# A change to a kernel

A Trainium2 kernel in raw Bass. Each change is traced through the code before it is run; then its result is given, and at the end why.

## The inputs

From the reference program:

~~~python
kernel_name = 'mk_flamingo_gated_d2_seqx_r4_4bfe82'
~~~

The reference program's inputs, by name, type and shape:

~~~text
x: float32 [4, 1024, 256]
ctx_1024: float32 [4, 77, 256]
mask_BxS2_bf0: bool [4, 77]
g_xattn: float32 [2]
g_ffn: float32 [2]
L0_xattn_Wq_c: float32 [256, 256]
L0_xattn_bq_c: float32 [256]
L0_xattn_Wk_s: float32 [256, 256]
L0_xattn_bk_s: float32 [256]
L0_xattn_Wv_s: float32 [256, 256]
L0_xattn_bv_s: float32 [256]
L0_xattn_Wq_s: float32 [256, 256]
L0_xattn_bq_s: float32 [256]
L0_xattn_Wk_c: float32 [256, 256]
L0_xattn_bk_c: float32 [256]
L0_xattn_Wv_c: float32 [256, 256]
L0_xattn_bv_c: float32 [256]
L0_xattn_Wg: float32 [256, 512]
L0_xattn_bg: float32 [256]
L0_ffn_Wr: float32 [256, 8]
L0_ffn_Wi: float32 [8, 256, 256]
L0_ffn_Wo: float32 [8, 256, 256]
L1_xattn_W: float32 [256, 256]
L1_xattn_b: float32 [256]
L1_ffn_w1_w: float32 [1024, 256]
L1_ffn_w1_s: float32 [1024]
L1_ffn_w2_w: float32 [1024, 256]
L1_ffn_w2_s: float32 [1024]
L1_ffn_h1_w: float32 [1024, 1024]
L1_ffn_h1_s: float32 [1024]
L1_ffn_h2_w: float32 [1024, 1024]
L1_ffn_h2_s: float32 [1024]
L1_ffn_w3_w: float32 [256, 1024]
L1_ffn_w3_s: float32 [256]
~~~

## The kernel

This version passes the check below. Parts that the changes do not touch are left out, as marked.

~~~python
from contextlib import ExitStack
import numpy as np
import concourse.bass as bass
from concourse import mybir
F32 = mybir.dt.float32
F32R = mybir.dt.float32r
BF16 = mybir.dt.bfloat16
I32 = mybir.dt.int32
U8 = mybir.dt.uint8
U16 = mybir.dt.uint16
ALU = mybir.AluOpType
ACT = mybir.ActivationFunctionType
X = mybir.AxisListType.X
P = 128
B, S, D, L = 4, 1024, 256, 77
KC = D // P
JT = S // P
NT = B * JT
G = 4
NG = NT // G
GN = G * P
E = 8
HID = 1024
HC = HID // P
BL = B * L
NW = (2 * KC + 2 * HC) * HID + HC * D
SLICE = 2048
REST_SLICES = (NW - HC * HID) // SLICE
NCHECK = NW // SLICE
# ... lines 30 to 33 left out
LP = 96
# ... lines 35 to 41 stand in the diff
def program(nc, d):
    ctx = ExitStack()
    with ctx:
# ... lines 45 to 47 left out
        cursor = {k: v[0] for k, v in room.items()}
        bytes_of = {U8: 1, U16: 2, BF16: 2}
        def place(region, name, shape, dt=F32, at=None):
# ... lines 51 to 56 left out
        def sem(name):
            return ctx.enter_context(nc.semaphore(name))
# ... lines 59 to 71 left out
        sc1 = place("small", "mlp_scales", [P, 4, HC])
        sc3 = place("small", "mlp_out_scale", [P, D])
        nmc = place("small", "neg_max_c", [P, G])
        ric = place("small", "inv_sum_c", [P, G])
        onec = place("small", "ones_column", [P, 1])
# ... lines 77 to 82 stand in the diff
        wi = place("weights", "expert_in", [P, KC, E, D])
        wo_at = cursor["weights"]
# ... lines 85 to 88 left out
        VVh = place("weights", "values_and_gate_high", [LP, B, 2 * D], F32R,
                    at=cursor["weights"] - 2 * KC * BL * 4 + B * 2 * D * 4)
# ... lines 91 to 110 left out
        n_h2, n_rest = HC * HID, NW - HC * HID
# ... lines 112 to 115 left out
        mlp_f, mlp_r, at = {}, {}, 0
# ... lines 117 to 122 left out
        assert n_h2 * 4 <= wi_at - h2_at and n_rest % SLICE == 0 and n_h2 % SLICE == 0
        wk = room["work"][0]
# ... lines 125 to 133 stand in the diff
        ctxr = place("work", "context", [L, B, D])
        VT = place("work", "values_T", [P, KC, BL])
        P2T = place("work", "probs_back_T", [P, JT, L], at=cursor["work"] - KC * BL * 4)
        A1 = place("work", "score_map", [P, KC, BL])
# ... lines 138 to 147 stand in the diff
        vf = place("work", "values_and_gate", [L, 2, 2 * D])
        SSf = place("work", "sub2char_and_gate", [L, 2 * D], at=cursor["work"] - 4 * D * 4)
        cursor["work"] += 2 * D * 4
        c1f = place("work", "score_bias", [2, BL], at=cursor["work"] - 4 * D * 4)
        c1h = place("work", "score_bias_high", [2, BL], F32R)
# ... lines 153 to 160 stand in the diff
        lgT = place("work", "logits_T", [E, GN])
# ... lines 162 to 170 left out
        rie = place("work", "expert_inv", [P, G])
# ... lines 172 to 202 stand in the diff
        cols_in = sem("bias_columns_loaded")
# ... lines 204 to 206 left out
        aw3_in = sem("other_weights_loaded")
# ... lines 208 to 211 left out
        rest_in = sem("mlp_rest_loaded")
# ... lines 213 to 217 left out
        zero_ready = sem("zero_rows_ready")
# ... lines 219 to 240 left out
        tp = sem("x_transposed_in_psum")
        xT_r = sem("x_transposed_saved")
        xupd = sem("x_updated")
# ... lines 244 to 271 left out
        lg_r = sem("router_exponent_ready")
        ee_r = sem("router_exp_ready")
        y_ps = sem("expert_outputs_in_psum")
        y_free = sem("expert_bank_free")
# ... lines 276 to 282 left out
        pt_ps = sem("probs_c_T_in_psum")
        pt_r = sem("probs_c_T_saved")
        o_ps = sem("attended_in_psum")
        yb_r = sem("context_projected_copied")
        tpc = sem("x_transposed_c_in_psum")
        xnc_r = sem("x_normalised_c_ready")
        xTc_r = sem("x_transposed_c_saved")
        xupc = sem("x_updated_c")
        stats_c = sem("ln_stats_c_ready")
        inv_c = sem("ln_rstd_c_ready")
# ... lines 293 to 298 left out
        fl_r = sem("flag_ready")
        d1_ps = sem("mlp_first_in_psum")
        sil_r = sem("silu_ready")
        h_r = sem("gated_hidden_ready")
        d2_ps = sem("mlp_hidden_in_psum")
        g_r = sem("gelu_ready")
# ... lines 305 to 310 stand in the diff
            return rows[:, ROWS.index(name), :]
        def wa(name):
            return aw[:, AW.index(name)]
        def of(t, i, *rest):
            return t[:, bass.ds(i, 1)].rearrange("p o c -> p (o c)")
        class Steps:
# ... lines 317 to 326 left out
            def enter(self, i, per):
                self.first = self.start + self.n
                self.start, self.n, self.per = self.first + i * per, 0, per
            def leave(self, passes):
                assert self.n == self.per, (self.n, self.per)
# ... lines 332 to 339 stand in the diff
        @block.sync
        def _(sp):
            sp.dma_start(ctxT[:], d["ctxT"]).then_inc(ctx_in, 16)
# ... lines 343 to 357 left out
                load_x(b)
# ... lines 359 to 365 stand in the diff
                sp.dma_start(h2_part[:].rearrange("p (k c) -> p k c", k=rows_k),
                             d["h2"][:, i * rows_k:(i + 1) * rows_k, :]).then_inc(part_in, 16)
                if i == 0:
                    for n in REST:
                        sp.dma_start(mlp_f[n], d[n]).then_inc(rest_in, 16)
            sp.wait_ge(y_ps, 4 * NT)
            sp.dma_start(mlp_f["h2"], d["h2"]).then_inc(h2_in, 16)
            with sp.Fori(0, NG) as n:
                sp.wait_ge(xupd, XUPD_A + G + n * G)
# ... lines 375 to 377 left out
            sp.wait_ge(out_done, 16 * NG)
# ... lines 379 to 381 left out
        def _(pe):
            mm = pe.matmul
            def transposes(src, slot, done):
                for k in range(KC):
                    last = pe.transpose(ps[:, slot, k * P:(k + 1) * P], src[:, k * P:(k + 1) * P], ident[:])
                last.then_inc(done, 1)
# ... lines 388 to 394 stand in the diff
                for m in range(KC):
# ... lines 396 to 508 left out
            def a_sum(b, j):
# ... lines 510 to 524 left out
                first, second = sum_banks(b, j)
# ... lines 526 to 530 left out
                mm(ps[:, second, 0:D], IT[:, t], SSh[:, b % 2, 0:D], start=True, stop=False)
# ... lines 532 to 540 stand in the diff
            pe.wait_ge(proj_v, 4)
# ... lines 542 to 549 stand in the diff
            a_back_scores(0)
            a_scores(0, 0)
            values(2)
# ... lines 553 to 559 stand in the diff
            a_pool(0, 0)
# ... lines 561 to 572 left out
            for c in range(1, B):
# ... lines 574 to 591 left out
                a_sum(c - 1, 7)
# ... lines 593 to 601 stand in the diff
                    transposes(xn[:, s * G + j, :], j % 2, tp)
            def b_route_T(g, s):
                pe.wait_ge(xT_r, NT + G + G * g)
                n = 0
                for k in range(KC):
                    for a, c in ((xTh, wrh), (xTl, wrh), (xTh, wrl)):
# ... lines 608 to 618 stand in the diff
            def b_experts(g, s, i):
                j, pair = pair_of(i)
                pe.wait_ge(y_free, 1 + i + 4 * G * g)
                n = 0
                for k in range(KC):
                    for a, c in ((xTh, wexp_h), (xTh, wexp_l), (xTl, wexp_h)):
                        last = mm(ps[:, 4 + i % 4, :], a[:, s, k, j * P:(j + 1) * P],
                                  c[:, k, pair * 2 * D:(pair + 1) * 2 * D],
# ... lines 627 to 645 stand in the diff
                pe.wait_ge(yb_r, b + 1)
                pe.wait_ge(xp_r, 2 * c + 2)
                for k in range(KC):
                    last = mm(ps[0:L, 2, :], yTb[:, k, :], xpT[:, k, :], start=(k == 0), stop=(k == KC - 1))
                last.then_inc(sc_ps, 1)
            def c_scores(c):
                pe.wait_ge(sc_s, c + 1)
                for j in range(G):
                    last = pe.transpose(ps[:, 3, j * L:(j + 1) * L], scT[:, j * P:(j + 1) * P], ident[0:L, 0:L])
                last.then_inc(sb_ps, 1)
            def c_probs_T(c):
                pe.wait_ge(ec_r, G * c + G)
# ... lines 658 to 706 stand in the diff
                    xT, ha, hb = (xdT_h, xdT_l), (ha_h, ha_l), (hb_h, hb_l)
# ... lines 708 to 715 left out
                def turn(n):
                    for j in range(G):
                        pe.wait_ge(xn_r, 2 * NT + 1 + j + G * n)
                        pe.wait_ge(xT_r, 2 * NT - 1 + j + G * n)
                        transposes(xd[:, j, :], j % 2, tp)
                def hidden_ready(n, layer, k):
                    if short:
                        pe.wait_ge(lo_r, 3 * HC * n + HC * layer + k + 1)
                    elif layer == 0:
# ... lines 725 to 752 stand in the diff
                        for c in range(HC):
# ... lines 754 to 756 left out
                            for k in range(HC):
                                if c == 0:
# ... lines 759 to 769 stand in the diff
                                hidden_ready(n, 2, k)
# ... lines 771 to 782 stand in the diff
                stage_d(True)
            with pe.Else():
                pe.wait_ge(again_in, 16 * (len(REST) + 1))
                stage_d(False)
        @block.scalar
# ... lines 788 to 793 stand in the diff
            def context_projected():
                for m in range(KC):
                    act.wait_ge(proj, 7 + m)
                    act.activation(ypT[:, m, :], ps[:, m, 0:BL], ACT.Relu, bias=col("b1", m)).then_inc(proj_s, 1)
            def values_high(b):
                act.wait_ge(val_v, 2 * b + 2)
                act.activation(VVh[0:L, b, :], vf[:, b % 2, :], ACT.Copy).then_inc(vh_r, 1)
# ... lines 801 to 903 left out
            def rest_slice(i, before):
                part = slice(i * SLICE, (i + 1) * SLICE) if isinstance(i, int) else bass.ds(i * SLICE, SLICE)
                examine(rest_raw[:, part], i, before)
                act.activation(rest_round[:, part], rest_raw[:, part], ACT.Copy).then_inc(rd_r, 1)
            def h2_slice(i, before):
                act.wait_ge(part_in, 16 * i + 16)
                examine(h2_part[:], REST_SLICES + i, before)
            def b_high(g, s, tiles):
                for j in tiles:
                    act.wait_ge(tp, NT + 1 + j + G * g)
                    act.activation(xTh[:, s, :, j * P:(j + 1) * P],
                                   ps[:, j % 2, 0:D].rearrange("p (k c) -> p k c", k=KC), ACT.Copy
                                   ).then_inc(xh_r, 1)
            def b_logits(g):
                act.wait_ge(rt_ps, g + 1)
                act.activation(lgT[:], ps[0:E, 0, :], ACT.Copy).then_inc(rt_s, 1)
            def b_exp(g):
                act.wait_ge(lg_r, g + 1)
                act.activation(pex[:], lsub[:], ACT.Exp).then_inc(ee_r, 1)
            def c_turn(c):
# ... lines 924 to 930 stand in the diff
                    act.activation(xpT[:, m, :], ps[:, 2 + m, :], ACT.Relu, bias=col("b1", m)).then_inc(xp_r, 1)
            def c_scores_T(c, b):
                act.wait_ge(sc_ps, c + 1)
                act.wait_ge(yb_r, b + 1)
                act.activation(scT[:], ps[0:L, 2, :], ACT.Identity, bias=mcolb[:, 0:1]).then_inc(sc_s, 1)
            def c_exp(c):
                act.wait_ge(mc_r, c + 1)
                for j in range(G):
                    act.activation(EC[:, j, :], ps[:, 3, j * L:(j + 1) * L], ACT.Exp, bias=nmc[:, j:j + 1],
# ... lines 940 to 961 stand in the diff
            b_high(1, 1, (2, 3))
# ... lines 963 to 966 left out
# ... lines 967 to 989 stand in the diff
                        act.wait_ge(tp, 2 * NT + 1 + j + G * n)
# ... lines 991 to 994 left out
                def high(c, full, part, ready, count):
# ... lines 996 to 1011 stand in the diff
                    for layer, (full, part) in enumerate(((hb_f, hb_h), (ha_f, ha_h))):
                        for c in range(HC):
                            q = 2 * HC * n + HC * layer + c + 1
                            act.wait_ge(d2_ps, q)
# ... lines 1016 to 1028 stand in the diff
                stage_d(True)
            with act.Else():
                act.wait_ge(rd_r, REST_SLICES)
                act.wait_ge(h2_rd, n_h2 // SLICE)
# ... lines 1033 to 1036 left out
        def _(dve):
# ... lines 1038 to 1053 left out
            def normalise(tile, dst, done=xn_r):
                dve.tensor_scalar(dst, of(x, tile), mv[:, bass.ds(tile, 1), 0:1].rearrange("p o c -> p (o c)"),
                                  rstd[:, bass.ds(tile, 1)], ALU.subtract, ALU.mult).then_inc(done, 1)
# ... lines 1057 to 1125 left out
                dve.tensor_copy(wa("Wv_c"), ps[:, 0, :].rearrange("p (k c) -> p k c", k=KC)).then_inc(fw_v, 1)
# ... lines 1127 to 1265 left out
            def b_norm(g, s, tiles):
                dve.wait_ge(tp, NT - G + G * g)
                for j in tiles:
                    normalise(G * g + j, xn[:, s * G + j, :])
# ... lines 1270 to 1318 left out
            def b_measure(g, half):
                wait_alone(y_free, 4 * G * g + 4 + (half + 1) * E)
                for j in (2 * half, 2 * half + 1):
                    measure(G * g + j, j)
            def b_end(g):
                b_measure(g, 1)
                aggregate(G * g, G, 0, stats)
            def c_batch(b):
                st.link(dve.tensor_copy(mcolb[:], mcol[:, bass.ds(b, 1)]))
                dve.tensor_copy(yTb[:], ypT[:, :, bass.ds(b * L, L)]).then_inc(yb_r, 1)
            def c_norm(c):
                dve.wait_ge(inv, INV_A + 1 + c)
                for j in range(G):
                    normalise(G * c + j, xnc[:, j, :], xnc_r)
            def c_max(c):
                dve.wait_ge(sb_ps, c + 1)
                dve.tensor_reduce(nmc[:], ps[:, 3, 0:G * L].rearrange("p (j c) -> p j c", j=G), X, ALU.max,
                                  negate=True).then_inc(mc_r, 1)
            def c_update(c):
                dve.wait_ge(o_ps, G * c + G)
                st.link(dve.reciprocal(ric[:], ps[:, 0:G, D:D + 1].rearrange("p j o -> p (j o)")))
                for j in range(G):
                    t = G * c + j
                    dve.scalar_tensor_tensor(of(x, t), ps[:, j, 0:D], ric[:, j:j + 1], of(x, t),
                                             ALU.mult, ALU.add).then_inc(xupc, 1)
            def c_stats(c):
                for j in range(G):
                    wait_alone(xupc, 2 + G * c + j)
                    measure(G * c + j, G + j)
                aggregate(G * c, G, G, stats_c)
# ... lines 1349 to 1402 stand in the diff
                            dve.wait_ge(xh_r, NT + G * n + j + 1)
# ... lines 1404 to 1411 left out
                def update(n, j):
# ... lines 1413 to 1463 stand in the diff
        def _(pool):
            st = Steps(pool, pstep)
            def invert(t0, n, n_stats, ready=stats, done=inv):
# ... lines 1467 to 1480 left out
            for b in range(B):
                if b + 2 < B:
                    invert((b + 2) * JT, JT, 2 * b + 6, stats_1, inv_1)
                for j in range(JT):
# ... lines 1485 to 1488 left out
                    pool.tensor_tensor(xt, xt, ub[:, j % 2, :], ALU.subtract).then_inc(xupd, 1)
                    if j == JT - 2:
                        invert(b * JT, G, 2 * b + 1)
# ... lines 1492 to 1515 stand in the diff
    lo = np.floor(pos).astype(np.int32)
# ... lines 1517 to 1522 left out
def kernel(**inputs):
# ... lines 1524 to 1526 left out
    def chunks(w):
        return np.ascontiguousarray(w.reshape(-1, P, w.shape[-1]).transpose(1, 0, 2))
# ... lines 1529 to 1532 left out
    weights = {"Wk_sT": a[pre + "Wk_s"].T, "Wq_sT": a[pre + "Wq_s"].T, "Wv_sT": a[pre + "Wv_s"].T,
# ... lines 1534 to 1538 left out
    f = "L1_ffn_"
# ... lines 1540 to 1545 stand in the diff
        "rows": np.stack([vectors[n] for n in ROWS]),
# ... lines 1547 to 1566 left out
~~~

## The check

Each version is built for the chip and then run in the instruction-level simulator with its race detector on. The run must end, and the outputs must be finite and agree with the reference within bounds. A version can fail by a data race, a semaphore race, a deadlock, NaN or inf, wrong values, a read of memory that it has not written, or a refusal by the build. The simulator fills memory that was never written with NaN and refuses most reads of bytes that still belong to an earlier tile. The race detector takes semaphore waits and drains, with what follows from them, as order. Queue order serves between TensorE's matmuls and transposes, except in the row-tile case below; on another engine it does not order a compute instruction's write after an earlier compute instruction's read, whatever the distance. It also counts as data races, when nothing orders them, two engines on one PSUM bank and 32-partition quadrant, reads included; two matmuls from different row tiles of one tiling mode into one bank and quadrant; and two Pool instructions in which different Q7 cores both read or both write the same 16 partitions, the cores being counted from each operand's start partition. A wait on an engine's compute instruction covers its earlier compute instructions. Most reads of SBUF or PSUM bytes last written under another tensor's name are refused, padding included.

## Change 1, to the kernel above

~~~diff
--- before.py
+++ after.py
@@ -35,7 +35,7 @@
 COLS = ["bk_s", "bq_s", "bv_s", "bv_c", "bq_c", "bk_c", "b1"]
 ROWS = ["bv_s", "bg", "bv_c"]
 REST = ["w1", "w2", "w3", "h1"]
-AW = ["Wk_sT", "Wq_sT", "Wq_c", "Wk_c", "W1T", "Wv_sT", "WgT0", "Wv_cT", "WgT1", "Wv_c"]
+AW = ["Wk_sT", "Wq_sT", "Wq_c", "Wk_c", "Wv_sT", "WgT0", "Wv_cT", "WgT1", "Wv_c"]
 XUPD_A = NT
 STATS_A = 2 * B
 UP_A = 0
@@ -77,6 +77,9 @@
         lowsum = place("small", "low_half_sums", [P, NCHECK])
         lowcol = place("small", "low_half_sum", [P, 1])
         flag = place("small", "weights_not_short", [1, 1])
+        yk = place("small", "context_kept", [LP, B, D + 1])
+        yTb = place("small", "context_projected_of_batch", [P, KC, L])
+        mcolb = place("small", "mask_bias_of_batch", [L, 1])
         wexp_h = place("weights", "expert_high", [P, KC, E * D], F32R)
         wexp_l = place("weights", "expert_low", [P, KC, E * D], F32R)
         wi_at = cursor["weights"]
@@ -125,9 +128,6 @@
         rows = place("work", "bias_rows", [L, len(ROWS), D])
         aw_at = cursor["work"]
         aw = place("work", "attention_weights", [P, len(AW), KC, D])
-        yk = place("work", "context_kept", [LP, B, D + 1])
-        yTb = place("work", "context_projected_of_batch", [P, KC, L])
-        mcolb = place("work", "mask_bias_of_batch", [L, 1])
         dead_at = cursor["work"]
         ctxT = place("work", "context_T", [P, KC, BL])
         E1 = place("work", "probs", [P, JT, L], at=cursor["work"] - KC * BL * 4)
@@ -138,10 +138,7 @@
         A2 = place("work", "score_map_back", [P, KC, BL])
         maskT = place("work", "mask_T", [L, B], U8)
         keep = place("work", "keep", [L, B])
-        mcol = place("work", "mask_bias", [L, B])
-        ypT = place("work", "context_projected_T", [P, KC, BL])
         c2 = place("work", "score_bias_back", [L, B])
-        dump = place("work", "examined", [P, SLICE], BF16)
         xn = place("work", "x_normalised", [P, JT, D])
         xt_at = cursor["work"]
         xnT = place("work", "x_normalised_T", [P, KC, S])
@@ -153,8 +150,6 @@
         onef = place("work", "ones", [2, P])
         cursor["work"] += 4 * D * 4 - 2 * 1248 - P * 4
         P2 = place("work", "probs_back", [L, S])
-        xTh = place("work", "x_T_high", [P, 2, KC, GN], F32R, at=xt_at)
-        xTl = place("work", "x_T_low", [P, 2, KC, GN], F32R)
         wr = place("work", "router", [P, KC, E])
         wrh = place("work", "router_high", [P, KC, E], F32R)
         wrl = place("work", "router_low", [P, KC, E], F32R)
@@ -172,31 +167,39 @@
         rig = place("work", "expert_inv_gated", [P, G])
         pm = place("work", "expert_masked", [P, G, E])
         coef = place("work", "expert_weight", [P, 2, G, E])
-        EC = place("work", "probs_c", [P, G, L], at=aw_at)
-        PT = place("work", "probs_c_T", [LP, GN])
-        assert cursor["work"] <= aw_at + AW.index("W1T") * KC * D * 4
-        xcT = place("work", "x_norm_c_T", [P, KC, GN], at=aw_at + (AW.index("W1T") + 1) * KC * D * 4)
-        xpT = place("work", "x_projected_T", [P, KC, GN])
-        scT = place("work", "scores_c_T", [L, GN])
+        assert cursor["work"] <= wk + 4 * HC * GN * 4
+        xTh = place("work", "x_T_high", [P, 2, KC, GN], F32R, at=aw_at)
         assert cursor["work"] <= dead_at
-        xnc = place("work", "x_norm_c", [P, G, D], at=dead_at)
-        h2_part = place("work", "mlp_h2_slice", [P, SLICE])
+        xTl = place("work", "x_T_low", [P, 2, KC, GN], F32R, at=xt_at)
+        h2_part = place("work", "mlp_h2_slice", [P, SLICE], at=dead_at)
+        dump = place("work", "examined", [P, SLICE], BF16)
+        assert dead_at >= aw_at + KC * GN * 8
         hb_h = place("work", "hidden_b_high", [P, HC, GN], F32R, at=wk)
         hb_at = cursor["work"]
         hb_l = place("work", "hidden_b_low", [P, HC, GN], F32R)
-        ha_at = cursor["work"]
-        xd = place("work", "x_norm_d", [P, G, D], at=ha_at - G * D * 4)
-        assert dead_at + G * D * 4 <= ha_at and dead_at <= ha_at - G * D * 4
+        xd = place("work", "x_norm_d", [P, G, D], at=hb_at)
+        assert hb_at + G * D * 4 <= dead_at and xt_at >= hb_at + G * D * 4
         hb_f = place("work", "hidden_b", [P, HC, GN], at=hb_at)
-        ha_h = place("work", "hidden_a_high", [P, HC, GN], F32R)
+        ha_h = place("work", "hidden_a_high", [P, HC, GN], F32R, at=hb_at + HC * GN * 4)
         hal_at = cursor["work"]
         ha_l = place("work", "hidden_a_low", [P, HC, GN], F32R)
         ha_f = place("work", "hidden_a", [P, HC, GN], at=hal_at)
+        xdh_at = cursor["work"]
         xdT_h = place("work", "x_norm_d_T_high", [P, KC, GN], F32R)
         xdl_at = cursor["work"]
         xdT_l = place("work", "x_norm_d_T_low", [P, KC, GN], F32R)
         xdT_f = place("work", "x_norm_d_T", [P, KC, GN], at=xdl_at)
+        ud_at = cursor["work"]
         ud = place("work", "update_d", [P, 2, D])
+        xnc = place("work", "x_norm_c", [P, G, D], at=xdh_at)
+        xpT = place("work", "x_projected_T", [P, KC, GN], at=xdh_at)
+        xcT = place("work", "x_norm_c_T", [P, KC, GN], at=xdl_at)
+        scT = place("work", "scores_c_T", [L, GN], at=xdl_at)
+        PT = place("work", "probs_c_T", [L, GN], at=ud_at)
+        EC = place("work", "probs_c", [P, G, L])
+        w1t = place("work", "context_weight", [P, KC, D])
+        ypT = place("work", "context_projected_T", [P, KC, BL])
+        mcol = place("work", "mask_bias", [L, B])
         ps = ctx.enter_context(nc.psum_tensor("psum", [P, 8, 512], F32))
         ctx_in = sem("context_T_loaded")
         aw0_in = sem("first_weight_loaded")
@@ -305,6 +308,7 @@
         hi_r = sem("hidden_high_ready")
         lo_r = sem("hidden_low_ready")
         d4_ps = sem("mlp_output_in_psum")
+        xd_free = sem("mlp_hidden_first_low_read")
         def col(name, m):
             return cols[:, COLS.index(name), m:m + 1]
         def row(name):
@@ -332,8 +336,8 @@
                 self.start, self.n = self.first + passes * self.per, 0
         def sum_banks(b, j):
             return (2, 3) if b == B - 1 else (j % 2, 2 + j % 2)
-        def d_bank(c, first):
-            return (4 if first else 2) + 2 * (c % 2)
+        def d_bank(c):
+            return 2 + 2 * (c % 2)
         def pair_of(i):
             return 2 * (i // E) + i % 2, i % E // 2
         block = ctx.enter_context(nc.Block())
@@ -359,7 +363,7 @@
             sp.wait_ge(fin, NT)
             sp.wait_ge(th_r, NT)
             sp.wait_ge(xupd, NT)
-            for i, examined in enumerate((0, 1, 4, 7)):
+            for i, examined in enumerate((0, 1, 4, 6)):
                 if i:
                     sp.wait_ge(ck_r, examined)
                 rows_k = SLICE // HID
@@ -388,7 +392,7 @@
             def project(w, bank):
                 for m in range(KC):
                     for k in range(KC):
-                        last = mm(ps[:, bank + m, 0:BL], wa(w)[:, k, m * P:(m + 1) * P], ctxT[:, k, :],
+                        last = mm(ps[:, bank + m, 0:BL], w[:, k, m * P:(m + 1) * P], ctxT[:, k, :],
                                   start=(k == 0), stop=(k == KC - 1))
                     last.then_inc(proj, 1)
             def score_map(w, src, bank):
@@ -532,9 +536,9 @@
                 mm(ps[:, second, 0:D], IT[:, t], SSl[:, b % 2, 0:D], start=False, stop=True).then_inc(fin, 1)
             pe.wait_ge(ctx_in, 16)
             pe.wait_ge(aw0_in, 16)
-            project("Wk_sT", 0)
+            project(wa("Wk_sT"), 0)
             pe.wait_ge(aw1_in, 16)
-            project("Wq_sT", 2)
+            project(wa("Wq_sT"), 2)
             pe.wait_ge(aw2_in, 16)
             pe.wait_ge(proj_v, 2)
             score_map("Wq_c", KT, 4)
@@ -542,8 +546,8 @@
             score_map("Wk_c", QT, 0)
             pe.wait_ge(cols_in, N_COLS)
             score_biases()
-            pe.wait_ge(aw3_in, 16)
-            project("Wv_sT", 2)
+            pe.wait_ge(aw3_in, 32)
+            project(wa("Wv_sT"), 2)
             a_turn(0, range(JT))
             values(0)
             values(1)
@@ -553,7 +557,7 @@
             a_scores(0, 1)
             values(3)
             pe.wait_ge(map_v, 4)
-            project("W1T", 0)
+            project(w1t, 0)
             a_probs_back_T(0)
             gate_product()
             expert(0)
@@ -593,9 +597,7 @@
                 a_probs_T(c)
             pe.wait_ge(ua_r, NT - JT)
             pe.wait_ge(ub_r, NT - JT)
-            def b_turn(g, s, tiles, before):
-                if before is not None:
-                    pe.wait_ge(xupc, 1 + G * before)
+            def b_turn(g, s, tiles):
                 for j in tiles:
                     pe.wait_ge(xn_r, NT + 1 + j + G * g)
                     pe.wait_ge(xT_r, NT - 1 + j + G * g)
@@ -608,11 +610,13 @@
                         last = mm(ps[0:E, 0, :], c[:, k, :], a[:, s, k, :], start=(n == 0), stop=(n == 3 * KC - 1))
                         n += 1
                 last.then_inc(rt_ps, 1)
-            def b_route(g):
+            def b_route(g, before):
                 if not isinstance(g, int):
                     pe.compute_val(g + 1)
                 pe.wait_ge(const_ready, 4)
                 pe.wait_ge(rt_s, g + 1)
+                if before is not None:
+                    pe.wait_ge(lg_r, before + 1)
                 for j in range(G):
                     last = pe.transpose(ps[:, 1, j * E:(j + 1) * E], lgT[:, j * P:(j + 1) * P], ident[0:E, 0:E])
                 last.then_inc(rb_ps, 1)
@@ -627,19 +631,15 @@
                                   start=(n == 0), stop=(n == 3 * KC - 1))
                         n += 1
                 last.then_inc(y_ps, 1)
-            def c_turn(c, before):
-                if before is not None:
-                    pe.wait_ge(xupc, 1 + G * before)
+            def c_turn(c):
                 for j in range(G):
                     pe.wait_ge(xnc_r, 1 + j + G * c)
-                    if j >= 2:
-                        pe.wait_ge(xTc_r, G * c + (j - 1))
-                    transposes(xnc[:, j, :], 2 + j % 2, tpc)
+                    transposes(xnc[:, j, :], j, tpc)
             def c_project(c):
                 pe.wait_ge(xTc_r, G * c + G)
                 for m in range(KC):
                     for k in range(KC):
-                        last = mm(ps[:, 2 + m, :], wa("W1T")[:, k, m * P:(m + 1) * P], xcT[:, k, :],
+                        last = mm(ps[:, 2 + m, :], w1t[:, k, m * P:(m + 1) * P], xcT[:, k, :],
                                   start=(k == 0), stop=(k == KC - 1))
                     last.then_inc(xp_ps, 1)
             def c_scores_T(c, b):
@@ -658,49 +658,56 @@
                 for j in range(G):
                     last = pe.transpose(ps[0:L, 2, j * P:(j + 1) * P], EC[:, j, :], ident[:])
                 last.then_inc(pt_ps, 1)
-            def c_attend(c, b, routed):
+            def c_attend(c, b):
                 pe.wait_ge(pt_r, c + 1)
-                if routed is not None:
-                    pe.wait_ge(lg_r, routed + 1)
                 for j in range(G):
-                    mm(ps[:, j, 0:D + 1], PT[:, j * P:(j + 1) * P], of(yk, b), start=True, stop=True
+                    mm(ps[:, j, 0:D + 1], PT[:, j * P:(j + 1) * P], of(yk, b)[0:L], start=True, stop=True
                        ).then_inc(o_ps, 1)
             def check_weights():
+                pe.wait_ge(xupc, 1 + G)
                 pe.wait_ge(fl_v, 1)
                 mm(ps[0:1, 1, 0:1], lowcol[:], onec[:], start=True, stop=True).then_inc(fl_ps, 1)
-            def bc_pass(g, s, c, b, before, ahead):
-                steps = {}
-                if ahead:
-                    steps[2] = [lambda: b_turn(g + 1, 1 - s, (0, 1), before)]
-                    steps[4] = [lambda: b_turn(g + 1, 1 - s, (2, 3), None)]
-                    steps[6] = [lambda: b_route_T(g + 1, 1 - s)]
-                    steps[9] = [lambda: b_route(g + 1)]
-                if c is not None:
-                    steps[5] = [lambda: c_turn(c, None if ahead else before)]
-                    steps[7] = [lambda: c_project(c)]
-                    steps[8] = [lambda: c_scores_T(c, b)]
-                    steps.setdefault(9, []).append(lambda: c_scores(c))
-                    steps[11] = [lambda: c_probs_T(c)]
-                    steps[13] = [lambda: c_attend(c, b, g + 1 if ahead else None)]
-                if not ahead:
-                    steps[5].append(check_weights)
-                    steps[13].insert(0, lambda: pe.wait_ge(fl_r, 1))
+            def b_pass(g, s, before):
                 for i in range(G * E // 2):
                     b_experts(g, s, i)
-                    if c is None and i % 2 == 0:
+                    if before is None and i % 2 == 0:
                         a_sum(B - 1, i // 2)
-                    for step in steps.get(i, ()):
-                        step()
-            b_turn(0, 0, range(G), None)
+                    if i == 2:
+                        b_turn(g + 1, 1 - s, (0, 1))
+                    if i == 4:
+                        b_turn(g + 1, 1 - s, (2, 3))
+                    if i == 6:
+                        b_route_T(g + 1, 1 - s)
+                    if i == 9:
+                        b_route(g + 1, g)
+            def b_last_pass(g, s):
+                for i in range(G * E // 2):
+                    b_experts(g, s, i)
+                    if i == 3:
+                        pe.wait_ge(lg_r, NG)
+                        c_turn(0)
+                    if i == 5:
+                        c_project(0)
+                    if i == 6:
+                        c_scores_T(0, 0)
+                    if i == 7:
+                        c_scores(0)
+                    if i == 9:
+                        c_probs_T(0)
+                    if i == 11:
+                        c_attend(0, 0)
+                    if i == 14:
+                        check_weights()
+            b_turn(0, 0, range(G))
             b_route_T(0, 0)
-            b_route(0)
-            bc_pass(0, 0, None, None, None, True)
+            b_route(0, None)
+            b_pass(0, 0, None)
             pe.wait_ge(ua_r, NT)
             pe.wait_ge(ub_r, NT)
             with pe.Fori(0, NG // 2 - 1) as i:
-                bc_pass(2 * i + 1, 1, 2 * i, i, 2 * i, True)
-                bc_pass(2 * i + 2, 0, 2 * i + 1, i, 2 * i + 1, True)
-            bc_pass(NG - 1, 1, NG - 2, B - 1, NG - 2, False)
+                b_pass(2 * i + 1, 1, 2 * i)
+                b_pass(2 * i + 2, 0, 2 * i + 1)
+            b_last_pass(NG - 1, 1)
             def stage_d(short):
                 if short:
                     w = mlp_r
@@ -725,28 +732,20 @@
                         pe.wait_ge(h_r, HC * n + k + 1)
                     else:
                         pe.wait_ge(g_r, 2 * HC * n + HC * (layer - 1) + k + 1)
-                def group(n, ahead, first=False):
-                    chain = {0: lambda: c_turn(NG - 1, NG - 1), 1: lambda: c_project(NG - 1),
-                             2: lambda: c_scores_T(NG - 1, B - 1), 3: lambda: c_scores(NG - 1),
-                             5: lambda: c_probs_T(NG - 1), 7: lambda: c_attend(NG - 1, B - 1, None)}
+                def group(n, b):
                     pe.wait_ge(xT_r, 2 * NT + G + G * n)
-                    if first:
-                        pe.wait_ge(y_free, 4 * NT + 4)
                     for c in range(HC):
-                        a = d_bank(c, first)
                         if c >= 2:
                             pe.wait_ge(h_r, HC * n + c - 1)
-                        elif not first:
+                        elif not isinstance(n, int) or n:
                             pe.wait_ge(up_r, UP_A + G * n - 2 + 2 * c)
-                        for name, bank in (("w1", a), ("w2", a + 1)):
+                        elif c:
+                            pe.wait_ge(y_free, 4 * NT + 4)
+                        for name, bank in (("w1", d_bank(c)), ("w2", d_bank(c) + 1)):
                             for k in range(KC):
                                 last = product(ps[:, bank, :], [w[name][:, k, c * P:(c + 1) * P]],
                                                [t[:, k, :] for t in xT], None, KC, k)
                         last.then_inc(d1_ps, 1)
-                        if first and c in chain:
-                            chain[c]()
-                    if first:
-                        pe.wait_ge(h_r, HC)
                     for layer, (name, src) in enumerate((("h1", ha), ("h2", hb))):
                         if short and layer:
                             pe.wait_ge(h2_rd, n_h2 // SLICE)
@@ -759,11 +758,27 @@
                                     hidden_ready(n, layer, k)
                                 last = product(ps[:, 6 + c % 2, :], [w[name][:, k, c * P:(c + 1) * P]],
                                                [t[:, k, :] for t in src], None, HC, k)
+                                if layer and c == HC - 1 and k == 1:
+                                    last.then_inc(xd_free, 1)
                             last.then_inc(d2_ps, 1)
-                    if first:
-                        pe.wait_ge(xupc, 1 + NT)
+                            if b is None:
+                                continue
+                            if layer == 0 and c == 1:
+                                c_turn(n + 1)
+                            if layer == 0 and c == 2:
+                                c_project(n + 1)
+                            if layer == 0 and c == 3:
+                                c_scores_T(n + 1, b)
+                            if layer == 0 and c == 4:
+                                c_scores(n + 1)
+                            if layer == 0 and c == 6:
+                                c_probs_T(n + 1)
+                            if layer == 1 and c == 0:
+                                c_attend(n + 1, b)
+                    if b is not None:
+                        pe.wait_ge(xupc, 1 + G * n + 2 * G)
                     for j in range(G):
-                        if j == 2 and ahead:
+                        if j == 1 and b is not None:
                             turn(n + 1)
                         for k in range(HC):
                             if j == 0:
@@ -771,12 +786,12 @@
                             last = product(ps[:, 2 + j, 0:D], [t[:, k, j * P:(j + 1) * P] for t in ha],
                                            [w["w3"][:, k, :]], None, HC, k)
                         last.then_inc(d4_ps, 1)
-                pe.wait_ge(xupc, 1 + G * (NG - 1))
                 turn(0)
-                group(0, True, first=True)
-                with pe.Fori(1, NG - 1) as n:
-                    group(n, True)
-                group(NG - 1, False)
+                group(0, 0)
+                with pe.Fori(0, NG // 2 - 1) as i:
+                    group(2 * i + 1, i + 1)
+                    group(2 * i + 2, i + 1)
+                group(NG - 1, None)
             pe.wait_ge(fl_r, 1)
             long = pe.value_load(flag[:].bitcast(I32))
             with pe.If(long == 0):
@@ -788,6 +803,7 @@
         def _(act):
             for first, end, done in ((0, 1, aw0_in), (1, 2, aw1_in), (2, 4, aw2_in), (4, len(AW), aw3_in)):
                 act.dma_start(aw[:, first:end], d["aw"][:, first:end]).then_inc(done, 16)
+            act.dma_start(w1t[:], d["w1T"]).then_inc(aw3_in, 16)
             act.dma_start(IT_f[:], d["interp"]).then_inc(it_in, 16)
             act.wait_ge(small_in, N_SMALL)
             act.activation(gt[:], graw[:], ACT.Tanh).then_inc(gate_ready, 1)
@@ -924,7 +940,7 @@
                 for j in range(G):
                     act.wait_ge(tpc, 1 + j + G * c)
                     act.activation(xcT[:, :, j * P:(j + 1) * P],
-                                   ps[:, 2 + j % 2, 0:D].rearrange("p (k c) -> p k c", k=KC), ACT.Copy).then_inc(xTc_r, 1)
+                                   ps[:, j, 0:D].rearrange("p (k c) -> p k c", k=KC), ACT.Copy).then_inc(xTc_r, 1)
             def c_project(c):
                 for m in range(KC):
                     act.wait_ge(xp_ps, 2 * c + m + 1)
@@ -940,22 +956,12 @@
                                    scale=1.0).then_inc(ec_r, 1)
             def c_probs_T(c):
                 act.wait_ge(pt_ps, c + 1)
-                act.activation(PT[0:L, :], ps[0:L, 2, :], ACT.Copy).then_inc(pt_r, 1)
-            def bc_pass(g, s, c, b):
-                if g is not None:
-                    b_high(g, s, range(G))
-                if c is not None:
-                    c_turn(c)
-                if g is not None:
-                    b_logits(g)
-                if c is not None:
-                    c_project(c)
-                    c_scores_T(c, b)
-                    c_exp(c)
-                    c_probs_T(c)
-                if g is not None:
-                    b_exp(g)
-            bc_pass(0, 0, None, None)
+                act.activation(PT[:], ps[0:L, 2, :], ACT.Copy).then_inc(pt_r, 1)
+            def b_pass(g, s):
+                b_high(g, s, range(G))
+                b_logits(g)
+                b_exp(g)
+            b_pass(0, 0)
             a_sum(B - 1, 0)
             b_high(1, 1, (0, 1))
             a_sum(B - 1, 1)
@@ -967,23 +973,31 @@
             b_exp(1)
             a_sum(B - 1, 6)
             a_sum(B - 1, 7)
-            act.wait_ge(zero_ready, 8)
-            with act.Fori(0, NG // 2 - 1) as i:
-                bc_pass(2 * i + 2, 0, 2 * i, i)
-                h2_slice(i, 3 * i)
-                bc_pass(2 * i + 3, 1, 2 * i + 1, i)
-                act.wait_ge(rest_in, 16 * len(REST))
-                rest_slice(2 * i, 3 * i + 1)
-                rest_slice(2 * i + 1, 3 * i + 2)
-            h2_slice(n_h2 // SLICE - 1, NCHECK - 2)
-            rest_slice(REST_SLICES - 1, NCHECK - 1)
-            c_turn(NG - 2)
+            b_pass(2, 0)
+            h2_slice(0, 0)
+            b_pass(3, 1)
+            act.wait_ge(rest_in, 16 * len(REST))
+            rest_slice(0, 1)
+            rest_slice(1, 2)
+            b_pass(4, 0)
+            h2_slice(1, 3)
+            rest_slice(2, 4)
+            b_pass(5, 1)
+            h2_slice(2, 5)
+            rest_slice(3, 6)
+            b_pass(6, 0)
+            h2_slice(3, 7)
+            rest_slice(4, 8)
+            b_pass(7, 1)
+            rest_slice(5, 9)
+            rest_slice(6, 10)
+            c_turn(0)
+            c_project(0)
+            c_scores_T(0, 0)
+            c_exp(0)
+            c_probs_T(0)
             act.wait_ge(fl_ps, 1)
             act.activation(flag[:], ps[0:1, 1, 0:1], ACT.Copy).then_inc(fl_r, 1)
-            c_project(NG - 2)
-            c_scores_T(NG - 2, B - 1)
-            c_exp(NG - 2)
-            c_probs_T(NG - 2)
             def stage_d(short):
                 def turn(n):
                     for j in range(G):
@@ -996,16 +1010,11 @@
                     if short:
                         act.wait_ge(ready, count)
                         act.activation(part[:, c, :], full[:, c, :], ACT.Copy).then_inc(hi_r, 1)
-                def group(n, ahead, first=False):
-                    chain = {0: lambda: c_turn(NG - 1), 1: lambda: c_project(NG - 1),
-                             2: lambda: c_scores_T(NG - 1, B - 1), 4: lambda: c_exp(NG - 1),
-                             6: lambda: c_probs_T(NG - 1)}
+                def group(n, b):
                     for c in range(HC):
                         act.wait_ge(d1_ps, HC * n + c + 1)
-                        act.activation(ha_f[:, c, :], ps[:, d_bank(c, first), :], ACT.Silu,
+                        act.activation(ha_f[:, c, :], ps[:, d_bank(c), :], ACT.Silu,
                                        scale=sc1[:, 0, c:c + 1]).then_inc(sil_r, 1)
-                        if first and c in chain:
-                            chain[c]()
                         if c >= 1:
                             high(c - 1, ha_f, ha_h, h_r, HC * n + c)
                     high(HC - 1, ha_f, ha_h, h_r, HC * n + HC)
@@ -1016,13 +1025,26 @@
                             act.activation(full[:, c, :], ps[:, 6 + c % 2, :], ACT.Gelu,
                                            scale=sc1[:, 2 + layer, c:c + 1]).then_inc(g_r, 1)
                             high(c, full, part, g_r, q)
-                    if ahead:
+                            if b is None or layer:
+                                continue
+                            if c == 1:
+                                c_turn(n + 1)
+                            if c == 2:
+                                c_project(n + 1)
+                            if c == 3:
+                                c_scores_T(n + 1, b)
+                            if c == 5:
+                                c_exp(n + 1)
+                            if c == 6:
+                                c_probs_T(n + 1)
+                    if b is not None:
                         turn(n + 1)
                 turn(0)
-                group(0, True, first=True)
-                with act.Fori(1, NG - 1) as n:
-                    group(n, True)
-                group(NG - 1, False)
+                group(0, 0)
+                with act.Fori(0, NG // 2 - 1) as i:
+                    group(2 * i + 1, i + 1)
+                    group(2 * i + 2, i + 1)
+                group(NG - 1, None)
             act.wait_ge(fl_r, 1)
             long = act.value_load(flag[:].bitcast(I32))
             with act.If(long == 0):
@@ -1349,54 +1371,53 @@
             def check_weights():
                 dve.wait_ge(ck_r, NCHECK)
                 dve.tensor_reduce(lowcol[:], lowsum[:], X, ALU.add).then_inc(fl_v, 1)
-            def bc_pass(g, s, c, b, ahead, c_before):
-                steps = {m: [] for m in range(G * E // 4)}
-                if ahead:
-                    b_norm(g + 1, 1 - s, (0, 1))
-                    steps[0].append(lambda: b_low(g + 1, 1 - s, (0, 1)))
-                    steps[2].append(lambda: b_low(g + 1, 1 - s, (2, 3)))
-                    steps[5].append(lambda: b_route(g + 1, 1 - s))
-                if c is not None:
-                    b_end(c)
-                if ahead:
-                    b_norm(g + 1, 1 - s, (2, 3))
-                if c is not None:
-                    steps[1].append(lambda: c_norm(c))
-                    if b is not None:
-                        steps[1].append(lambda: c_batch(b))
-                    steps[4].append(lambda: c_max(c))
-                    steps[6].append(lambda: c_update(c))
-                if not ahead:
-                    steps[1].append(check_weights)
-                steps[3].append(lambda: b_measure(g, 0))
-                if c_before is not None:
-                    steps[3].append(lambda: c_stats(c_before))
+            def b_pass(g, s, first=False):
+                b_norm(g + 1, 1 - s, (0, 1))
+                if not first:
+                    b_end(g - 1)
+                b_norm(g + 1, 1 - s, (2, 3))
                 for m in range(G * E // 4):
-                    if c is None:
+                    if first:
                         a_sum(B - 1, m)
                         if m >= 2:
                             a_measure(B - 1, (m - 2,))
                     b_add(g, s, m)
-                    for step in steps[m]:
-                        step()
-            dve.memset(PT[64:LP], 0.0).then_inc(zero_ready, 1)
-            dve.wait_ge(zero_ready, 8)
+                    if m == 0:
+                        b_low(g + 1, 1 - s, (0, 1))
+                    if m == 2:
+                        b_low(g + 1, 1 - s, (2, 3))
+                    if m == 3:
+                        b_measure(g, 0)
+                    if m == 5:
+                        b_route(g + 1, 1 - s)
+            def b_last_pass(g, s):
+                c_batch(0)
+                c_norm(0)
+                b_end(g - 1)
+                for m in range(G * E // 4):
+                    b_add(g, s, m)
+                    if m == 2:
+                        check_weights()
+                    if m == 3:
+                        c_max(0)
+                        b_measure(g, 0)
+                    if m == 5:
+                        c_update(0)
+                        c_stats(0)
             b_route(0, 0)
-            bc_pass(0, 0, None, None, True, None)
+            b_pass(0, 0, True)
             a_measure(B - 1, (6, 7))
             dve.wait_ge(inv, INV_A)
-            bc_pass(1, 1, 0, 0, True, None)
-            bc_pass(2, 0, 1, None, True, 0)
-            with dve.Fori(1, NG // 2 - 1) as i:
-                st.enter(i - 1, BC_STEPS)
-                bc_pass(2 * i + 1, 1, 2 * i, i, True, 2 * i - 1)
-                bc_pass(2 * i + 2, 0, 2 * i + 1, None, True, 2 * i)
-            st.leave(NG // 2 - 2)
-            bc_pass(NG - 1, 1, NG - 2, B - 1, False, NG - 3)
+            with dve.Fori(0, NG // 2 - 1) as i:
+                st.enter(i, B_STEPS)
+                b_pass(2 * i + 1, 1)
+                b_pass(2 * i + 2, 0)
+            st.leave(NG // 2 - 1)
+            b_last_pass(NG - 1, 1)
+            def norm(n):
+                for j in range(G):
+                    normalise(G * n + j, xd[:, j, :])
             def stage_d(short):
-                def norm(n):
-                    for j in range(G):
-                        normalise(G * n + j, xd[:, j, :])
                 def low_turn(n):
                     if short:
                         for j in range(G):
@@ -1413,51 +1434,56 @@
                     dve.wait_ge(d4_ps, G * n + j + 1)
                     dve.wait_ge(xupd, XUPD_A - 1 + j + G * n)
                     dve.tensor_tensor(ud[:, j % 2, :], ps[:, 2 + j, 0:D], sc3[:], ALU.mult).then_inc(up_r, 1)
-                def group(n, ahead, first=False):
-                    chain = {3: lambda: c_max(NG - 1)}
+                def group(n, b, fetch):
+                    if fetch:
+                        c_batch(b)
                     for c in range(HC):
                         dve.wait_ge(sil_r, HC * n + c + 1)
-                        dve.scalar_tensor_tensor(ha_f[:, c, :], ps[:, d_bank(c, first) + 1, :], sc1[:, 1, c:c + 1],
+                        dve.scalar_tensor_tensor(ha_f[:, c, :], ps[:, d_bank(c) + 1, :], sc1[:, 1, c:c + 1],
                                                  ha_f[:, c, :], ALU.mult, ALU.mult).then_inc(h_r, 1)
                         if c:
                             low(c - 1, ha_f, ha_h, ha_l, 3 * HC * n + c)
-                        if first and c in chain:
-                            chain[c]()
                     low(HC - 1, ha_f, ha_h, ha_l, 3 * HC * n + HC)
-                    if first:
-                        c_update(NG - 1)
-                        c_stats(NG - 1)
-                        dve.wait_ge(inv_c, NG)
+                    if b is not None:
+                        c_norm(n + 1)
                     for layer, (full, part, rest) in enumerate(((hb_f, hb_h, hb_l), (ha_f, ha_h, ha_l))):
                         for c in range(HC):
                             low(c, full, part, rest, 3 * HC * n + HC * (layer + 1) + c + 1)
-                    if ahead:
-                        dve.wait_ge(d2_ps, 2 * HC * n + 2 * HC)
+                            if b is None:
+                                continue
+                            if layer == 0 and c == 4:
+                                c_max(n + 1)
+                            if layer == 1 and c == 0:
+                                c_update(n + 1)
+                            if layer == 1 and c == 1:
+                                c_stats(n + 1)
+                    if b is not None:
+                        dve.wait_ge(inv_c, n + 2)
+                        dve.wait_ge(xd_free, n + 1)
                         norm(n + 1)
                     update(n, 0)
+                    if b is not None:
+                        low_turn(n + 1)
                     update(n, 1)
-                    if ahead:
-                        low_turn(n + 1)
                     update(n, 2)
                     update(n, 3)
-                norm(0)
                 low_turn(0)
-                b_end(NG - 1)
-                dve.wait_ge(tp, 2 * NT + G)
-                c_norm(NG - 1)
-                c_stats(NG - 2)
-                group(0, True, first=True)
-                with dve.Fori(1, NG - 1) as n:
-                    group(n, True)
-                group(NG - 1, False)
+                group(0, 0, False)
+                with dve.Fori(0, NG // 2 - 1) as i:
+                    st.enter(i, D_STEPS)
+                    group(2 * i + 1, i + 1, True)
+                    group(2 * i + 2, i + 1, False)
+                st.leave(NG // 2 - 1)
+                group(NG - 1, None, False)
             dve.wait_ge(inv_c, 1)
-            dve.wait_ge(tpc, NT - G)
-            steps_before = st.n
+            norm(0)
+            b_end(NG - 1)
+            steps_before = st.start + st.n
             dve.wait_ge(fl_r, 1)
             long = dve.value_load(flag[:].bitcast(I32))
             with dve.If(long == 0):
                 stage_d(True)
-            st.n = steps_before
+            st.start, st.n = steps_before, 0
             with dve.Else():
                 stage_d(False)
         @block.gpsimd
@@ -1492,24 +1518,30 @@
                 invert(b * JT + G, G, 2 * b + 2)
             invert(0, G, STATS_A + 1)
             invert(G, G, STATS_A + 2)
-            with pool.Fori(2, NG) as g:
-                st.enter(g - 2, 2)
-                invert(G * (g - 2), G, g - 1, stats_c, inv_c)
+            with pool.Fori(2, NG - 1) as g:
+                st.enter(g - 2, 1)
                 invert(G * g, G, STATS_A + 1 + g)
-            st.leave(NG - 2)
+            st.leave(NG - 3)
+            invert(0, G, 1, stats_c, inv_c)
+            invert(G * (NG - 1), G, STATS_A + NG)
             pool.wait_ge(h2_in, 16)
             for i in range(n_h2 // SLICE):
                 part = slice(i * SLICE, (i + 1) * SLICE)
                 pool.tensor_copy(h2_round[:, part], h2_raw[:, part]).then_inc(h2_rd, 1)
-            for c in (NG - 2, NG - 1):
-                invert(G * c, G, c + 1, stats_c, inv_c)
-            with pool.Fori(0, NG) as n:
+            def add(n):
                 for j in range(G):
                     pool.wait_ge(up_r, UP_A + 1 + G * n + j)
                     xt = of(x, G * n + j)
                     pool.tensor_tensor(xt, xt, ud[:, j % 2, :], ALU.add).then_inc(xupd, 1)
+            with pool.Fori(0, NG - 1) as n:
+                st.enter(n, 1)
+                invert(G * n + G, G, n + 2, stats_c, inv_c)
+                add(n)
+            st.leave(NG - 1)
+            add(NG - 1)
 INV_A = 2 * B
-BC_STEPS = 2 * (1 + G + 1 + G + 5 + G * E // 2 + 2 * G + 1 + 2 * G) + 1
+B_STEPS = 2 * (1 + G + 1 + G + 5 + G * E // 2 + 2 * G)
+D_STEPS = 1 + 2 * (1 + 2 * G)
 def interpolation():
     pos = (np.arange(S, dtype=np.float32) + np.float32(0.5)) * np.float32(L / S) - np.float32(0.5)
     pos = np.clip(pos, np.float32(0), np.float32(L - 1))
@@ -1540,6 +1572,7 @@
     arrays = {
         "x": a["x"],
         "aw": np.stack([chunks(weights[n]) for n in AW], 1),
+        "w1T": chunks(weights["W1T"]),
         "ctxT": chunks(ctxt.reshape(B * L, D).T),
         "ctx": np.ascontiguousarray(ctxt.transpose(1, 0, 2)),
         "cols": np.stack([column(vectors[n]) for n in COLS], 1),
~~~

### Trace

1. The diff, hunk by hunk.
 - `AW` loses W1T, so `aw` has 9 entries. New `w1t` is loaded on `aw3_in`, now waited at 32.
 - `yk`, `yTb`, `mcolb` move to "small"; `mcol`, `ypT`, `dump` move within "work".
 - `xTh` goes to `aw_at`, `xTl` to `xt_at`, `h2_part` and `dump` to `dead_at`, `xd` to `hb_at`.
 - `xnc`/`xpT` share `xdT_h`, `xcT`/`scT` share `xdT_l`, `PT` shares `ud_at`. `EC` follows.
 - New semaphore `xd_free`; `d_bank` always uses banks 2 to 5; the SP thresholds become 0, 1, 4, 6.
 - PE, ACT and DVE: stage b runs alone, c turn 0 runs in the last b pass, and c turn n+1 runs inside MLP group n.
 - `PT` loses its zero rows. `c_attend` uses `[0:L]`.
 - Pool: `invert` for c turn n+1 alternates with `add(n)`. Step constants change.

2. Layout of "work" as offsets from `wk`. `rows` takes 3072, `aw` 9*2048 = 18432, so `dead_at` is 21504. `hb_h` is 0..16384, `hb_l`/`hb_f` 16384..32768, `ha_h` to 49152, `ha_l` to 65536. `xdT_h` is 65536..69632, `xdT_l` 69632..73728, `ud` [P,2,256] 73728..75776. `PT` [77,512] is 2048 bytes at 73728, exactly the two slots of `ud` on partitions 0 to 76. The later tensors end near 81.6 KB. The region limits stand in left-out lines, so the total cannot be formed. `xd` at 16384..20480 meets both printed asserts.

3. Does `xTh` at `aw_at` destroy live weights? It covers 8192 bytes, entries 0 to 3 of `aw`, used by the first projections and score maps. ACT writes it after `tp` above NT, which PE issues long afterwards. Closed by `act.wait_ge(tp, NT + 1 + j + G * g)`.

4. Is a slice of `h2_part` overwritten before it is examined? ACT order is h0(0), r0(1), r1(2), h1(3), r2(4), h2(5), r3(6), h3(7), r4(8), r5(9), r6(10). h0 is done at count 1, h1 at 4, h2 at 6. The tuple `(0, 1, 4, 6)` agrees, and NCHECK = 22528/2048 = 11 matches.

5. Stage b banks: does `b_turn(g + 1)` on bank 1 collide with DVE's read of routing g? `xn_r` for g+1 comes from DVE after `b_route(g)`, so the wait in `b_turn` covers it. Bank 0 was read by ACT before `rt_s`, which PE also awaited.

6. The last b pass: `c_turn(0)` takes banks 0 to 3 after `lg_r >= NG`; the experts use 4 to 7. `check_weights` writes bank 1 after `xupc >= 1 + G`, so `c_update(0)` has read it. The `flag` read precedes `turn(0)` through `fl_r`. No collision there.

7. Banks in group n. `c_turn(n + 1)` follows layer 0, c = 1, whose `hidden_ready` waits have seen all eight `ha` chunks, so banks 2 to 5 have been read. Banks 0 and 1 were read before `xT_r >= 2NT + G + G*n`. Later steps go through `xTc_r`, `xp_r`, `sc_s`, `ec_r`, `pt_r`. The w3 products into 2 to 5 wait `xupc, 1 + G * n + 2 * G`, the full update n+1.

8. Can the interleaving deadlock? For n = 0: DVE normalises turn 1 after the first MLP layer; PE transposes it after c = 1; ACT projects after 2 and scores after 3; DVE takes the maximum after low(4); ACT exponentiates after gelu 5; PE transposes after product 6; ACT copies `PT` after gelu 6; PE attends after layer 1, c = 0. Every producer stands before its consumer. Pool's `invert(G * n + G, G, n + 2, ...)` needs `c_stats(n + 1)`, and `add(n)` comes after it; DVE waits for that invert before `update(n, 0)`. No cycle. Batch indices: group 1 and group 2 use c = 2 and 3, batch 1, which is right.

9. Does `norm(n + 1)` overwrite `hb` still being read? `xd` covers chunks 0 and 1 of `hb_l`. `xd_free` fires on the last layer-1 product at k == 1, and DVE waits `xd_free, n + 1`. The next `hb_f` write follows `d2_ps`, after PE's transposes of `xd`.

10. The overlays on `xdT`: DVE's `c_norm(n + 1)` writes `xnc` over `xdT_h` after `sil_r` of all eight chunks, hence after `d1_ps`. `xpT` follows the transposes of `xnc`, and `scT` follows the projection through `sc_ps`. Each is closed by its own chain.

11. `PT` over `ud`, one direction: DVE's `update(n, 0)` writes `ud` after PE read `PT`. `c_update` waits `o_ps, G * c + G`, earlier on DVE. Closed.

12. The other direction: ACT writes `PT` for turn n+1 in group n, after Pool has read `ud` for group n-1? Take n = 1. Pool's `add(0)` reads slots 0, 1, 0, 1 and raises `xupd` to NT+4. DVE's `update(0, 3)` waits `xupd, XUPD_A - 1 + 3`, NT+2, so it proves only the adds of j = 0 and 1. The adds of j = 2 and 3 are proved to DVE first by `update(1, 0)` and `update(1, 1)`, waiting for NT+3 and NT+4 at the end of group 1.

13. ACT's `PT` copy for turn 2 comes in group 1, layer 0, c = 6, and waits only `pt_ps`. Its ancestry: PE waits `up_r` (DVE's multiply into `ud`, not Pool's read), `h_r`, `lo_r` or `g_r`, `xnc_r`, `ec_r`; DVE's `c_norm(2)` waits `inv`, raised before stage D; `c_max` waits `sb_ps`. The `inv_c` value DVE saw in group 0 is n+2 = 2, which Pool raised before `add(0)`. The next, 3, follows `c_stats(2)`, itself after this `PT` was used. `xupd` is otherwise awaited in stage D by SP, for output.

14. So Pool's reads of `ud` for j = 2 and 3 of group 0 are unordered with ACT's write of `PT` to the same bytes. The Trainium skill's overview says the engines run in parallel and synchronise only through semaphores. The case repeats for each later group with a c turn. Some left-out lines inside stage D define layer helpers; none printed supplies this edge.

15. Forecast: all other overlays close, on banks and on SBUF. The `PT`/`ud` pair lacks a Pool-to-ACT wait, and the race detector should report a write against an earlier unordered read on any schedule. The unseen space limits are a smaller risk.

Verdict before the run: it fails with a data race (chance of passing: 13 in 100).

### Result

The version failed with a data race.

~~~text
RaceCondition: Single-core race (core 0)
WRITE(probs_c_T_159) without proper synchronization with prior op READ(update_d_154) which is Pool instruction #124, but this WRITE is only synchronized with Pool instructions through #123.
Prior Instruction I-10355 :  PL TensorTensor out=[dt.float32@x_residual_49_set:R[Pool_tmp_10360][[8192, 128], [1, 256]]] in=[dt.float32@x_residual_49_set:R[Pool_tmp_10360][[8192, 128], [1, 256]], dt.float32@update_d_154_set:[[512, 128], [1, 256]]] op=AluOpType.add  update:S[x_updated]++1
Current Instruction I-6106 : ACT Activation wait:S[probs_c_T_in_psum]>=R[Activation_tmp_6075] out=[dt.float32@probs_c_T_159_set:[[512, 77], [1, 512]]] in=[dt.float32@psum_set+1024:[[4096, 77], [1, 512]], 0, 1, 0] func=ActivationFunctionType.Copy  update:S[probs_c_T_saved]++1
~~~

## Trying a fix

Steps 12 to 14 found this. Pool instruction #124, TensorTensor I-10355, is the `add` reading slot 0 of `update_d_154`, at j = 2; #123 fits j = 1. ACT's I-6106 is the `PT` copy. A repair must give ACT the previous group's complete `xupd` count before that copy.

~~~diff
--- before.py
+++ after.py
@@ -1037,4 +1037,5 @@
                                 c_exp(n + 1)
                             if c == 6:
+                                act.wait_ge(xupd, XUPD_A + G * n)
                                 c_probs_T(n + 1)
                     if b is not None:
~~~

Before group n copies `PT`, `XUPD_A + G * n` covers all adds of earlier groups, hence both slots of `ud` and DVE's writes there. For n = 0 the count is already met. Those adds need only DVE's updates of group n - 1 and an earlier invert, so no cycle forms. Pool's increments are in order. The remaining risk is a later race in groups 1 to 6, or wrong values, hidden by this stop. Chance of passing: 82 in 100.

The patched version passed the check.

The pass confirms that `act.wait_ge(xupd, XUPD_A + G * n)` orders the `PT` copy after the earlier adds, and that no later fault was hidden; the patched version was not run on a chip. The patch cures the fault. It gives up the overlap of that copy with the last adds of the previous group, and keeps the whole change. The repair need not be ACT's own wait on `xupd`, as the try says it must: a wait for the same count on DVE before `c_max(n + 1)` would reach the copy through `mc_r`, `ec_r` and `pt_ps`, and `PT` on bytes of its own would need no such wait, if the region has room. Neither is run.

## Why change 1 failed

The deciding rule is in the Trainium skill's overview: engines run in parallel and synchronise only through semaphores, and unsynchronised access to the same memory is a real hazard. Before the change `PT` lay after `EC` at `aw_at`, on bytes apart from `ud`, so the copy needed no order against Pool's reads of `ud`. On a chip a result can be wrong if Pool lags; how often its timing would show it is not run.

The trace in hindsight. Steps 12 to 14 decided it. One clause of step 12 is false, without effect on the verdict: the adds of j = 2 and 3 are not proved to DVE first by `update(1, 0)` and `update(1, 1)`. In group 1 `dve.wait_ge(inv_c, n + 2)` asks for 3, which Pool raises after `add(0)`, and it stands before those updates. As step 13 says, that 3 follows `c_stats(2)`, after this `PT` was used, so it cannot order the copy. Step 2 could not total the space because the limits stand in left-out lines; that doubt of step 15 is settled, since the version built and ran. Step 14 also rested on unprinted stage D lines holding no such edge, which the message confirms. For the simulator, the pass of the patched version, which differs by one wait, supports the overlays and banks closed in steps 3 to 11; on a chip they are not run.

To carry over. When a change places a new tile over a small double-buffered tile in a loop, check that its writer is ordered, by its own wait or through a chain of waits, after the last reads of the previous trip, not just those that the double buffer's own slot-reuse wait covers.
